# A change to a kernel

A Trainium2 kernel in raw Bass. Each change is traced through the code before it is run; then its result is given, and at the end why.

## The inputs

From the reference program:

~~~python
kernel_name = 'mk_hybrid_d1_jaxref_r8_3efc69'
~~~

The reference program's inputs, by name, type and shape:

~~~text
L0_attn_a_x: float32 [16, 256, 128]
L0_attn_a_Wq: float32 [128, 128]
L0_attn_a_bq: float32 [128]
L0_attn_a_Wk: float32 [128, 128]
L0_attn_a_bk: float32 [128]
L0_attn_a_Wv: float32 [128, 128]
L0_attn_a_bv: float32 [128]
L0_attn_a_Wo: float32 [128, 128]
L0_attn_a_bo: float32 [128]
L0_attn_a_nrope_freq: float32 [1]
L0_attn_b_attn_w: float32 [384, 128]
L0_attn_b_attn_b: float32 [384]
L0_attn_b_out_w: float32 [128, 128]
L0_attn_b_out_b: float32 [128]
L0_ffn_w1_w: float32 [512, 128]
L0_ffn_w1_s: float32 [512]
L0_ffn_w2_w: float32 [512, 128]
L0_ffn_w2_s: float32 [512]
L0_ffn_h1_w: float32 [512, 512]
L0_ffn_h1_s: float32 [512]
L0_ffn_h2_w: float32 [512, 512]
L0_ffn_h2_s: float32 [512]
L0_ffn_w3_w: float32 [128, 512]
L0_ffn_w3_s: float32 [128]
~~~

## The kernel

This version passes the check below. Parts that the changes do not touch are left out, as marked.

~~~python
from contextlib import ExitStack
import concourse.bass as bass
import numpy as np
from concourse import mybir
F32 = mybir.dt.float32
F32R = mybir.dt.float32r
BF16 = mybir.dt.bfloat16
I32 = mybir.dt.int32
ALU = mybir.AluOpType
ACT = mybir.ActivationFunctionType
AX = mybir.AxisListType
P = 128
B, T, E = 16, 256, 128
SEQS = 2
TOK = SEQS * T
TILES = TOK // P
BLOCKS = B * T // TOK
HID = 512
KC = HID // P
WCOLS = 2 * HID + 2 * KC * HID + KC * E
HA, DA = 2, 64
HALF_A = DA // 2
BASE_FREQUENCY, MIN_L = 10000.0, 0.83
SDT_L = (BASE_FREQUENCY - MIN_L * BASE_FREQUENCY) * 2.0
ANGLE_STEP = 2.0 * np.pi / (T - 1)
BELOW_PI = 3.1415925
SCALE_A = DA**-0.5
HB, DB = 16, 8
GROUPS = 4
QUART = P // GROUPS
SCALE_B = DB**-0.5
MASKED = -1e30
EPS = 1e-5
COLS = {}
# ... lines 35 to 37 left out
N_COLS = sum(n for _, n in COLS.values())
ROWS = ("bv", "bo", "w3s", "bv_b", "bo_b")
class Block:
    def __init__(self, pair, odd):
        self.pair, self.odd = pair, odd
        self.t = 2 * pair + odd
    def after(self, n):
        return Block(self.pair + (self.odd + n) // 2, (self.odd + n) % 2)
class Stage:
    def __init__(self, sp, act, dve, pool, pe, done=None):
        self.sp, self.act, self.dve, self.pool, self.pe, self.done = sp, act, dve, pool, pe, done
def build(nc, io, layers=("A", "F", "B", "F")):
    ctx = ExitStack()
    with ctx:
        scope = [ctx]
        def sb(name, shape, dt=F32):
            return scope[-1].enter_context(nc.sbuf_tensor(name, shape, dt))
        def sem(name):
            return ctx.enter_context(nc.semaphore(name))
        banks = [ctx.enter_context(nc.psum_tensor(f"bank{i}", [P, 512], F32)) for i in range(5)]
        banks3 = ctx.enter_context(nc.psum_tensor("banks3", [P, 3, 512], F32))
        X = sb("X", [P, B * T // P, E])
# ... lines 60 to 70 left out
        def col(name, i=0):
            at, _ = COLS[name]
            return cols[:, at + i:at + i + 1]
        def row4(name):
            return rows[:, ROWS.index(name):ROWS.index(name) + 1, :].to_broadcast([P, TILES, E])
        def xblk(t):
            return X[:, bass.ds(TILES * t, TILES), :]
# ... lines 78 to 84 left out
        def sp_load_tables(sp):
            sp.dma_start(cols[:, :], io["cols"]).then_inc(s_in, 16)
            sp.dma_start(X[:, 0:TILES, :], x_dram[:, 0:TILES, :]).then_inc(s_x0, 16)
            sp.dma_start(rows[:, :, :], io["rows"].rearrange("p (r e) -> p r e", e=E)).then_inc(s_in, 16)
        def pool_constants(pool):
            nc.gpsimd.memset(eps_t[:, :], EPS).then_inc(s_const, 1)
            nc.gpsimd.memset(mhalf[:, :], -0.5).then_inc(s_const, 1)
            nc.gpsimd.memset(ident[:, :], 0.0).then_inc(s_const, 1)
            pool.wait_ge(s_const, 3)
            nc.gpsimd.affine_select(out=ident[:, :], in_=ident[:, :], compare_op=ALU.not_equal, fill=1.0,
                                    base=0, pattern=[[-1, P]], channel_multiplier=1).then_inc(s_const, 1)
        CONSTANTS = 4
        class Norm:
            def __init__(self, layer):
                self.stats = sem(f"{layer}_ln_stats")
                self.moments = sem(f"{layer}_ln_moments")
                self.veps = sem(f"{layer}_ln_variance_eps")
                self.rstd = sem(f"{layer}_ln_rstd")
                self.xn = sem(f"{layer}_xn_ready")
                self.read = sem(f"{layer}_xn_transposed")
# ... lines 105 to 117 left out
            def pool(self, pool, b):
                t = b.t
                pool.wait_ge(self.moments, TILES * (t + 1))
                nc.gpsimd.tensor_tensor(veps[:, :], mv[:, :, 1], eps_t[:, :], ALU.add).then_inc(self.veps, 1)
                pool.wait_ge(self.veps, t + 1)
                pool.wait_ge(self.xn, TILES * t)
                nc.gpsimd.tensor_tensor(rstd[:, :], veps[:, :], mhalf[:, :], ALU.pow).then_inc(self.rstd, 1)
            def pe(self, pe, b, bank):
                pe.wait_ge(self.xn, TILES * (b.t + 1))
                for s in range(TILES):
                    last = nc.tensor.transpose(bank[:, s * P:(s + 1) * P], xn[:, s, :], ident[:, :])
                last.then_inc(self.read, 1)
        def mm(out, lhsT, rhs, start=True, stop=True):
            return nc.tensor.matmul(out, lhsT, rhs, start=start, stop=stop)
        def project(bank, w, xT):
            return mm(bank[:, :], w, xT)
        def token_major(bank, xT, w):
            for s in range(TILES):
                last = mm(bank[:, s * P:(s + 1) * P], xT[:, s * P:(s + 1) * P], w)
            return last
        def tiles_of(bank):
            return bank[:, :].rearrange("p (s e) -> p s e", s=TILES)
        def wait(engine, semaphore, value):
            if not isinstance(value, int) or value > 0:
                engine.wait_ge(semaphore, value)
        def run_odd(engine, body):
            body(engine, Block(0, 0), False, True)
            with engine.Fori(0, BLOCKS // 2 - 1) as i:
                body(engine, Block(i, 1), True, True)
                body(engine, Block(i + 1, 0), True, True)
            body(engine, Block(BLOCKS // 2 - 1, 1), True, False)
        def attention_a(x_ready_before):
            wA = sb("wA", [P, 6, E])
            WQ, WQR, WK, WKR, WV, WO = range(6)
            C = sb("cosines", [P, T])
            S = sb("sines", [P, T])
# ... lines 154 to 202 left out
            def sp_program(sp):
                sp.dma_start(wA[:, :, :], io["wA"].rearrange("p (w e) -> p w e", e=E)).then_inc(s_w, 16)
                sp.dma_start(X[:, TILES:, :], x_dram[:, TILES:, :]).then_inc(s_x1, 16)
            UNITS = SEQS * HA
            def unit(n):
                return n // HA, n % HA
            def pool_tables(pool):
                nc.gpsimd.iota(posi[:, :], pattern=[[1, T]], base=0, channel_multiplier=0).then_inc(s_tab, 1)
                pool.wait_ge(s_in, 32)
                pool.wait_ge(s_tabd, 3)
                nc.gpsimd.tensor_tensor(tcol[:, 3:4], tcol[:, 2:3], col("exponent"), ALU.pow).then_inc(s_tab, 1)
            def act_tables(act):
                act.wait_ge(s_in, 32)
                nc.scalar.activation(tcol[:, 0:1], col("freq"), ACT.Exp, scale=-1.0).then_inc(s_taba, 1)
                act.wait_ge(s_tabd, 6)
                nc.scalar.activation(tab[1][:, :], tab[0][:, :], ACT.Sin).then_inc(s_taba, 1)
                nc.scalar.activation(tab[2][:, :], tab[3][:, :], ACT.Sin).then_inc(s_taba, 1)
            def dve_tables(dve):
# ... lines 221 to 225 left out
                nc.vector.tensor_scalar(tcol[:, 2:3], tcol[:, 4:5], SDT_L, MIN_L * BASE_FREQUENCY,
                                        ALU.mult, ALU.add).then_inc(s_tabd, 1)
                dve.wait_ge(s_tab, 2)
                nc.vector.tensor_copy(tab[1][:, :], posi[:, :]).then_inc(s_tabd, 1)
# ... lines 230 to 234 left out
                nc.vector.tensor_scalar(tab[3][:, :], tab[2][:, :], -1.0, float(np.pi / 2),
                                        ALU.mult, ALU.add).then_inc(s_tabd, 1)
                dve.wait_ge(s_taba, 3)
                nc.vector.tensor_tensor(tab[0][:, :], tab[1][:, :], tab[2][:, :], ALU.mult).then_inc(s_tabd, 1)
# ... lines 239 to 245 left out
            def pe_T(pe, n):
                pe.wait_ge(s_ro, 2 * n.t)
                norm.pe(pe, n, misc[0])
# ... lines 249 to 278 left out
            def pe_probT(pe, b, n):
                pe.wait_ge(s_no, UNITS * b.t + n + 1)
                if n >= 2:
                    pe.wait_ge(s_pc, UNITS * b.t + n - 1)
                for kc in range(2):
                    for qt in range(2):
                        last = nc.tensor.transpose(pT_bank[n % 2][:, kc * T + qt * P:kc * T + (qt + 1) * P],
                                                   prob[n % 2][:, qt, kc * P:(kc + 1) * P], ident[:, :])
                last.then_inc(s_pt, 1)
            def pe_pv(pe, b, n):
                s, h = unit(n)
                pe.wait_ge(s_pc, UNITS * b.t + n + 1)
                if n == 0:
                    pe.wait_ge(s_oc, b.t)
                    pe.wait_ge(s_vr, b.t + 1)
                for kc in range(2):
                    last = mm(o_bank[64 * h:64 * h + 64, s * T:(s + 1) * T],
                              v[b.odd][:, 2 * s + kc, 64 * h:64 * h + 64], probT[n % 2][:, kc, :],
                              start=kc == 0, stop=kc == 1)
                last.then_inc(s_pv, 1)
            def pe_out(pe, b):
                pe.wait_ge(s_oc, b.t + 1)
                pe.wait_ge(s_done, b.t)
                token_major(y_bank, oT, wA[:, WO, :]).then_inc(s_y, 1)
# ... lines 303 to 329 left out
            def pe_program(pe):
                pe.wait_ge(s_const, CONSTANTS)
                pe.wait_ge(s_w, 16)
                first = Block(0, 0)
                norm.pe(pe, first, misc[0])
                for which in ("q", "qr", "k", "kr", "v"):
                    pe_proj(pe, first, which)
                run_odd(pe, pe_body)
            def act_xT(act, n):
                act.wait_ge(norm.read, n.t + 1)
                nc.scalar.activation(xnT[n.odd][:, :], misc[0][:, :], ACT.Copy).then_inc(s_xT, 1)
            def act_exp(act, b, n):
                act.wait_ge(s_nm, UNITS * b.t + n + 1)
                if n >= 2:
                    act.wait_ge(s_pt, UNITS * b.t + n - 1)
                for qt in range(2):
                    last = nc.scalar.activation(prob[n % 2][:, qt, :], score[n % 2][:, qt * T:(qt + 1) * T], ACT.Exp,
                                                bias=nm[n % 2][:, qt:qt + 1], scale=SCALE_A,
                                                accum_out=total[n % 2][:, qt:qt + 1])
                last.then_inc(s_ex, 1)
            def act_probT(act, b, n):
                act.wait_ge(s_pt, UNITS * b.t + n + 1)
                if n >= 2:
                    act.wait_ge(s_pv, UNITS * b.t + n - 1)
                nc.scalar.activation(probT[n % 2][:, :, :], pT_bank[n % 2][:, :].rearrange("p (k q) -> p k q", k=2),
                                     ACT.Copy).then_inc(s_pc, 1)
            def act_body(act, b, before, more):
                act_exp(act, b, 0)
                act_exp(act, b, 1)
                act_probT(act, b, 0)
                if more:
                    act_xT(act, b.after(1))
                act_exp(act, b, 2)
                act_probT(act, b, 1)
                act_exp(act, b, 3)
                act_probT(act, b, 2)
                act_probT(act, b, 3)
            def act_program(act):
                act_xT(act, Block(0, 0))
                nc.scalar.preload_act_table(ACT.Exp)
                run_odd(act, act_body)
            def as_seqs(ap):
                return ap.rearrange("p (s t) -> p s t", s=SEQS)
            def dve_rope(dve, n, which):
                t = n.t
                k = which in ("k", "kr")
                if which in ("q", "k"):
                    dve.wait_ge(s_k if k else s_q, t + 1)
                    dve.wait_ge(s_ro, 2 * t + k)
                    nc.vector.scalar_tensor_tensor(
                        out=as_seqs(straight[:, :]), in0=as_seqs(misc[1][:, :]), scalar=col("bk" if k else "bq"),
                        in1=C[:, :].unsqueeze(1).to_broadcast([P, SEQS, T]), op0=ALU.add, op1=ALU.mult).then_inc(s_st, 1)
                else:
                    dve.wait_ge(s_kr if k else s_qr, t + 1)
                    nc.vector.scalar_tensor_tensor(
                        out=as_seqs(turned[:, :]), in0=as_seqs(misc[0][:, :]), scalar=col("bkr" if k else "bqr"),
                        in1=S[:, :].unsqueeze(1).to_broadcast([P, SEQS, T]), op0=ALU.add, op1=ALU.mult).then_inc(s_tu, 1)
            def dve_v(dve, n):
                dve.wait_ge(s_v, n.t + 1)
                nc.vector.tensor_tensor(v[n.odd][:, :, :], tiles_of(misc[1]), row4("bv"), ALU.add).then_inc(s_vr, 1)
            def dve_max(dve, b, n):
                dve.wait_ge(s_sc, UNITS * b.t + n + 1)
                nc.vector.reduce_max(mx[n % 2][:, :], score[n % 2][:, :].rearrange("p (q k) -> p q k", q=2),
                                     AX.X).then_inc(s_mx, 1)
                dve.wait_ge(s_mx, UNITS * b.t + n + 1)
                nc.vector.tensor_scalar_mul(nm[n % 2][:, :], mx[n % 2][:, :], -SCALE_A).then_inc(s_nm, 1)
            def dve_normalise(dve, b, n):
                dve.wait_ge(s_ex, UNITS * b.t + n + 1)
                nc.vector.reciprocal(inv[n % 2][:, :], total[n % 2][:, :]).then_inc(s_in_, 1)
                dve.wait_ge(s_in_, UNITS * b.t + n + 1)
                for qt in range(2):
                    last = nc.vector.tensor_scalar_mul(prob[n % 2][:, qt, :], prob[n % 2][:, qt, :],
                                                       inv[n % 2][:, qt:qt + 1])
                last.then_inc(s_no, 1)
            def dve_body(dve, b, before, more):
# ... lines 405 to 415 left out
                dve_normalise(dve, b, 2)
                if more:
                    dve_rope(dve, n, "qr")
                    dve_rope(dve, n, "k")
                dve_normalise(dve, b, 3)
                if more:
                    dve_rope(dve, n, "kr")
                dve.wait_ge(s_pv, UNITS * (b.t + 1))
                dve.wait_ge(s_y, b.t)
                nc.vector.tensor_copy(oT[:, :], o_bank[:, :]).then_inc(s_oc, 1)
                if more:
                    dve_v(dve, n)
                dve.wait_ge(s_y, b.t + 1)
                dve.wait_ge(s_bo, b.t + 1)
                nc.vector.tensor_tensor(xblk(b.t), tiles_of(y_bank), xblk(b.t), ALU.add).then_inc(s_done, 1)
            def dve_program(dve):
                first = Block(0, 0)
                dve.wait_ge(s_x0, 16)
                norm.dve(dve, first, True)
                dve.wait_ge(s_tr, 2)
                for which in ("q", "qr", "k", "kr"):
                    dve_rope(dve, first, which)
                dve_v(dve, first)
                dve.wait_ge(s_x1, 16)
                run_odd(dve, dve_body)
            def pool_rope(pool, n):
                t = n.t
                for k, (out, have) in enumerate(((qT, 1), (kT, 2))):
                    pool.wait_ge(s_st, 2 * t + have)
                    pool.wait_ge(s_tu, 2 * t + have)
                    nc.gpsimd.tensor_tensor(out[n.odd][:, :], straight[:, :], turned[:, :], ALU.add).then_inc(s_ro, 1)
            def pool_body(pool, b, before, more):
                if more:
                    norm.pool(pool, b.after(1))
                nc.gpsimd.tensor_tensor(xblk(b.t), xblk(b.t), row4("bo"), ALU.add).then_inc(s_bo, 1)
                if more:
                    pool_rope(pool, b.after(1))
            def pool_program(pool):
                first = Block(0, 0)
                norm.pool(pool, first)
                pool_rope(pool, first)
                run_odd(pool, pool_body)
            return Stage(done=s_done, sp=[sp_program], act=[act_tables, act_program],
                                   dve=[dve_tables, dve_program], pool=[pool_tables, pool_program], pe=[pe_program])
        ffn = {}
        def ffn_weights():
            whi = sb("whi", [P, WCOLS], F32R)
            wlo = sb("wlo", [P, WCOLS], F32R)
            piece = 704
            stage = sb("w_stage", [P, 2, piece])
            s_w = [sem(f"f_weights_loaded{i}") for i in range(2)]
            s_hi = sem("f_weights_hi")
            s_lo = sem("f_weights_lo")
            sc = sb("f_scales", [P, 2, KC])
            s_sc = sem("f_scales_ready")
            n = WCOLS // piece
            some = sb("f_lo_in_piece", [P, WCOLS // piece])
            some_row = sb("f_lo_in_row", [P, 1])
            ones = sb("f_ones", [P, 1])
            flag = sb("f_lo_anywhere", [1, 1], I32)
            s_sm = sem("f_lo_counted")
            s_cnt = sem("f_lo_summed")
            s_all = sem("f_lo_total")
            s_flag = sem("f_lo_flag_ready")
            def sp_split(sp):
                for i in range(n):
                    if i >= 2:
                        sp.wait_ge(s_sm, i - 1)
                    sp.dma_start(stage[:, i % 2, :], io["wF"][:, i * piece:(i + 1) * piece]).then_inc(s_w[i % 2], 16)
            def pool_split(pool):
                for i in range(n):
                    at = slice(i * piece, (i + 1) * piece)
                    pool.wait_ge(s_hi, i + 1)
                    nc.gpsimd.tensor_tensor(wlo[:, at], stage[:, i % 2, :], whi[:, at].bitcast(F32),
                                            ALU.subtract).then_inc(s_lo, 1)
            def act_split(act):
                for i in range(n):
                    act.wait_ge(s_w[i % 2], 16 * (i // 2 + 1))
                    nc.scalar.activation(whi[:, i * piece:(i + 1) * piece], stage[:, i % 2, :],
                                         ACT.Copy).then_inc(s_hi, 1)
            def dve_split(dve):
                dve.wait_ge(s_in, 32)
                s1, s2 = COLS["s1"][0], COLS["s2"][0]
                nc.vector.tensor_scalar_mul(sc[:, 0, :], cols[:, s1:s1 + KC], 0.5).then_inc(s_sc, 1)
                dve.wait_ge(s_sc, 1)
                nc.vector.tensor_tensor(sc[:, 1, :], sc[:, 0, :], cols[:, s2:s2 + KC], ALU.mult).then_inc(s_sc, 1)
                for i in range(n):
                    dve.wait_ge(s_lo, i + 1)
                    nc.vector.tensor_scalar(stage[:, i % 2, :], wlo[:, i * piece:(i + 1) * piece].bitcast(F32), 0.0, None,
                                            ALU.not_equal, ALU.add, accum_out=some[:, i:i + 1]).then_inc(s_sm, 1)
                nc.vector.memset(ones[:, :], 1.0).then_inc(s_sc, 1)
                dve.wait_ge(s_sm, n)
                nc.vector.reduce_sum(some_row[:, :], some[:, :], AX.X).then_inc(s_cnt, 1)
                dve.wait_ge(s_all, 1)
                nc.vector.tensor_copy(flag[:, :], banks[0][0:1, 0:1]).then_inc(s_flag, 1)
            def pe_split(pe):
                pe.wait_ge(s_cnt, 1)
                pe.wait_ge(s_sc, 3)
                mm(banks[0][0:1, 0:1], some_row[:, :], ones[:, :]).then_inc(s_all, 1)
            ffn.update(flag=flag, s_flag=s_flag, whi=whi, wlo=wlo, s_lo=s_lo, n=n, sc=sc, s_sc=s_sc)
            at = 0
            for name, k, m in (("w1", 1, HID), ("w2", 1, HID), ("h1", KC, HID), ("h2", KC, HID), ("w3", KC, E)):
                ffn[name] = [w[:, at:at + k * m].rearrange("p (k m) -> p k m", k=k) for w in (whi, wlo)]
                at += k * m
            return Stage(sp=[sp_split], act=[act_split], dve=[dve_split], pool=[pool_split], pe=[pe_split])
        def feed_forward(layer, x_before):
            F = layer
            ffn["xn"] = [[sb(f"{F}_xn_{part}{i}", [P, TOK], F32R) for i in range(2)] for part in ("hi", "lo")]
            ffn["h"] = [[sb(f"{F}_h_{part}{i}", [P, KC, TOK], F32R) for i in range(2)] for part in ("hi", "lo")]
            ffn["g1"] = [sb(f"{F}_g1_{part}", [P, KC, TOK], F32R) for part in ("hi", "lo")]
            ffn["g2"] = [sb(f"{F}_g2_{part}", [P, KC, TOK], F32R) for part in ("hi", "lo")]
            ffn["th"] = [sb(f"{F}_tanh{i}", [P, TOK]) for i in range(2)]
            ffn["u"] = [sb(f"{F}_gate{i}", [P, TOK]) for i in range(2)]
            ffn["hf"] = [sb(f"{F}_hidden{i}", [P, TOK]) for i in range(2)]
            ffn["gf"] = [sb(f"{F}_gelu{i}", [P, TOK]) for i in range(2)]
            ffn["y"] = sb(f"{F}_y", [P, TILES, E])
            norm = Norm(F)
            xhi, xlo = ffn["xn"]
            hhi, hlo = ffn["h"]
            g1hi, g1lo = ffn["g1"]
# ... lines 536 to 556 left out
            GENERAL = ((0, 0), (0, 1), (1, 0))
            WHOLE = ((0, 0), (0, 1))
            def product(out, w, x, kcs, sl, parts):
                terms = [(w[i][:, kc, sl], x[j][kc]) for kc in range(kcs) for i, j in parts]
                for n, (l, r) in enumerate(terms):
                    last = mm(out, l, r, start=n == 0, stop=n == len(terms) - 1)
                return last
            def pe_gate(pe, n, c, parts):
                t = n.t
                if c == 0:
                    pe.wait_ge(s_xlo, t + 1)
                    pe.wait_ge(s_xhi, t + 1)
                x = [[xhi[n.odd][:, :]], [xlo[n.odd][:, :]]]
                if c >= 2:
                    pe.wait_ge(s_hf[c % 2], 2 * t + c // 2)
                sl = slice(c * P, (c + 1) * P)
                product(a_bank[c % 2][:, :], ffn["w1"], x, 1, sl, parts)
                product(b_bank[c % 2][:, :], ffn["w2"], x, 1, sl, parts).then_inc(s_ab, 1)
            def pe_hidden(pe, b, second, parts, beside=None):
                t = b.t
                x = (g1hi, g1lo) if second else (hhi[b.odd], hlo[b.odd])
                w = ffn["h2" if second else "h1"]
                ready = s_glo if second else s_hlo
                for slot in range(2):
                    pe.wait_ge(ready[slot], 4 * t + 2 if second else 2 * t + 2)
                x = [[x[j][:, kc, :] for kc in range(KC)] for j in range(2)]
                for c in range(KC):
# ... lines 584 to 588 left out
            def pe_down(pe, b, parts):
                t = b.t
                for slot in range(2):
                    pe.wait_ge(s_glo[slot], 4 * t + 4)
                for s in range(TILES):
                    terms = [((g2hi, g2lo)[j][:, kc, s * P:(s + 1) * P], ffn["w3"][i][:, kc, :]) for kc in range(KC)
                             for i, j in parts]
                    for n, (l, r) in enumerate(terms):
                        last = mm(y_bank[:, s * P:(s + 1) * P], l, r, start=n == 0, stop=n == len(terms) - 1)
                last.then_inc(s_y, 1)
            def pe_blocks(pe, parts):
                def body(pe, b, before, one, two):
                    n1, n2 = b.after(1), b.after(2)
                    pe_hidden(pe, b, False, parts, (lambda c: pe_gate(pe, n1, c, parts)) if one else None)
                    if before:
                        if not one:
                            pe.wait_ge(s_ys, b.t - 1)
                        pe_down(pe, b.after(-1), parts)
                    pe_hidden(pe, b, True, parts, (lambda c: norm.pe(pe, n2, t_bank) if c == 2 else None) if two else None)
# ... lines 608 to 613 left out
            def pe_program(pe):
                if x_before is not None:
                    pe.wait_ge(x_before, BLOCKS)
                pe.wait_ge(ffn["s_lo"], ffn["n"])
                pe.wait_ge(ffn["s_flag"], 1)
                norm.pe(pe, Block(0, 0), t_bank)
                with pe.If(pe.value_load(ffn["flag"][0:1, 0:1], min_val=0, max_val=P * WCOLS) > 0):
                    pe_blocks(pe, GENERAL)
                with pe.Else():
                    pe_blocks(pe, WHOLE)
            def act_xhi(act, n):
                act.wait_ge(norm.read, n.t + 1)
                nc.scalar.activation(xhi[n.odd][:, :], t_bank[:, :], ACT.Copy).then_inc(s_xhi, 1)
            def act_tanh(act, n, c):
                act.wait_ge(s_ab, KC * n.t + c + 1)
                act.wait_ge(s_hf[c % 2], 2 * n.t + c // 2)
                nc.scalar.activation(th[c % 2][:, :], a_bank[c % 2][:, :], ACT.Tanh,
                                     scale=sc[:, 0, c:c + 1]).then_inc(s_th, 1)
            def act_gelu(act, b, second, c):
                hi = g2hi if second else g1hi
                act.wait_ge(s_z, 2 * KC * b.t + KC * second + c + 1)
                act.wait_ge(s_glo[c % 2], 4 * b.t + 2 * second + c // 2)
                scale = col("h2s" if second else "h1s", c)
                nc.scalar.activation(gf[c % 2][:, :], z_bank[c % 2], ACT.Gelu, scale=scale).then_inc(s_gf, 1)
                nc.scalar.activation(hi[:, c, :], z_bank[c % 2], ACT.Gelu, scale=scale).then_inc(s_ghi[c % 2], 1)
            def act_body(act, b, before, one, two):
                n1, n2 = b.after(1), b.after(2)
                for c in range(KC):
                    act_gelu(act, b, False, c)
                    if one:
                        act_tanh(act, n1, c)
                for c in range(KC):
                    act_gelu(act, b, True, c)
                    if two and c == 2:
                        act_xhi(act, n2)
            def act_program(act):
                act_xhi(act, Block(0, 0))
                act.wait_ge(ffn["s_sc"], 2)
                nc.scalar.preload_act_table(ACT.Gelu)
                for c in range(KC):
                    act_tanh(act, Block(0, 0), c)
                act_xhi(act, Block(0, 1))
                run_two(act, act_body)
            def dve_xlo(dve, n):
                dve.wait_ge(s_xhi, n.t + 1)
                nc.vector.tensor_tensor(xlo[n.odd][:, :], t_bank[:, :], xhi[n.odd][:, :].bitcast(F32),
                                        ALU.subtract).then_inc(s_xlo, 1)
            def dve_gates(dve, n):
                t = n.t
                for c in range(KC):
                    slot = c % 2
                    dve.wait_ge(s_th, KC * t + c + 1)
                    nc.vector.scalar_tensor_tensor(out=uu[slot][:, :], in0=th[slot][:, :], scalar=1.0,
                                                   in1=a_bank[slot][:, :], op0=ALU.add, op1=ALU.mult).then_inc(s_u, 1)
                    dve.wait_ge(s_u, KC * t + c + 1)
                    dve.wait_ge(s_hlo[slot], 2 * t + c // 2)
# ... lines 670 to 673 left out
            def dve_down(dve, b):
                dve.wait_ge(s_y, b.t + 1)
                nc.vector.tensor_tensor(y[:, :, :], tiles_of(y_bank), row4("w3s"), ALU.mult).then_inc(s_ys, 1)
                dve.wait_ge(s_ys, b.t + 1)
                nc.vector.tensor_tensor(xblk(b.t), y[:, :, :], xblk(b.t), ALU.add).then_inc(s_done, 1)
            def dve_body(dve, b, before, one, two):
                n1, n2 = b.after(1), b.after(2)
                if one:
# ... lines 682 to 689 left out
            def dve_program(dve):
                if x_before is not None:
                    dve.wait_ge(x_before, BLOCKS)
                else:
                    dve.wait_ge(s_x0, 16)
                    dve.wait_ge(s_x1, 16)
                norm.dve(dve, Block(0, 0), True)
                dve_xlo(dve, Block(0, 0))
                dve.wait_ge(s_in, 32)
                dve_gates(dve, Block(0, 0))
                norm.dve(dve, Block(0, 1), False)
                dve_xlo(dve, Block(0, 1))
                run_two(dve, dve_body)
                dve.wait_ge(s_done, BLOCKS - 1)
                dve_down(dve, Block(BLOCKS // 2 - 1, 1))
            def pool_hlo(pool, n, c):
                pool.wait_ge(s_hhi, KC * n.t + c + 1)
                nc.gpsimd.tensor_tensor(hlo[n.odd][:, c, :], hf[c % 2][:, :], hhi[n.odd][:, c, :].bitcast(F32),
                                        ALU.subtract).then_inc(s_hlo[c % 2], 1)
            def pool_glo(pool, b, second, c):
                hi, lo = (g2hi, g2lo) if second else (g1hi, g1lo)
                pool.wait_ge(s_gf, 2 * KC * b.t + KC * second + c + 1)
                pool.wait_ge(s_ghi[c % 2], 4 * b.t + 2 * second + c // 2 + 1)
                nc.gpsimd.tensor_tensor(lo[:, c, :], gf[c % 2][:, :], hi[:, c, :].bitcast(F32),
                                        ALU.subtract).then_inc(s_glo[c % 2], 1)
            def pool_body(pool, b, before, one, two):
                for c in range(KC):
                    pool_glo(pool, b, False, c)
                    if one:
                        pool_hlo(pool, b.after(1), c)
                for c in range(KC):
                    if two and c == 1:
                        norm.pool(pool, b.after(2))
                    pool_glo(pool, b, True, c)
            def pool_program(pool):
                norm.pool(pool, Block(0, 0))
                for c in range(KC):
                    pool_hlo(pool, Block(0, 0), c)
                norm.pool(pool, Block(0, 1))
                run_two(pool, pool_body)
            return Stage(done=s_done, sp=[], act=[act_program], dve=[dve_program], pool=[pool_program],
                                   pe=[pe_program])
        def attention_b(x_before):
            wB = sb("wB", [P, 4, E])
            WQ, WK, WV, WO = range(4)
            REP = 2 * DB
            ident_b = sb("b_ident", [P, P], BF16)
# ... lines 737 to 751 left out
            SLOTS = QUART // DB
            q_dram = [nc.dram_tensor(f"b_q_dram{i}", (HB, SLOTS, DB, TOK), F32) for i in range(2)]
            k_dram = [nc.dram_tensor(f"b_k_dram{i}", (HB, SLOTS, DB, TOK), F32) for i in range(2)]
            o_dram = nc.dram_tensor("b_o_dram", (GROUPS, P, TOK), F32)
# ... lines 756 to 788 left out
            UNITS = SEQS * HB
            STEPS = SEQS * GROUPS
            LOADS = 16 * (1 + GROUPS)
            P1_AT = {(0, 0): 0, (0, 1): 1, (1, 0): 2, (2, 0): 3, (2, 1): 4, (3, 0): 5, (4, 0): 6, (5, 0): 7}
            def group(n):
                return n // SEQS, n % SEQS
            def pe_T(pe, n):
                wait(pe, s_nm, n.t - 1)
                norm.pe(pe, n, misc)
            def pe_q(pe, n):
                pe.wait_ge(s_xT, n.t + 1)
                project(misc, wB[:, WQ, :], xnT[n.odd][:, :]).then_inc(s_q, 1)
            def pe_k(pe, n):
                pe.wait_ge(s_lo, 2 * n.t + 1)
                project(misc, wB[:, WK, :], xnT[n.odd][:, :]).then_inc(s_k, 1)
            def pe_v(pe, n, ks):
                pe.wait_ge(s_lo, ks)
                token_major(misc, xnT[n.odd], wB[:, WV, :]).then_inc(s_v, 1)
            def pe_out(pe, b):
                pe.wait_ge(s_on, b.t + 2)
                token_major(misc, oTn, wB[:, WO, :]).then_inc(s_y, 1)
            def pe_first(pe, m, n):
                g, s = group(n)
                if s == 0:
                    pe.wait_ge(s_ld[g][m.odd], LOADS * (m.pair + 1))
                pe.wait_ge(s_red, STEPS * m.t + n)
                at = s * T
# ... lines 816 to 824 left out
            def pe_maxT(pe, m):
                pe.wait_ge(s_mx, 4 * (m.t + 1))
                for tile in range(TILES):
                    last = nc.tensor.transpose(misc[0:HB, tile * P:(tile + 1) * P], mx[:, tile, :, :], ident[:, :])
                last.then_inc(s_mt, 1)
            def pe_second(pe, b, n, j):
                g, s = group(n)
                u = GROUPS * n + j
                slot = j % 2
                wait(pe, s_ex, UNITS * b.t + u - 1)
                at = s * T
                k, q = kz[b.odd][:, g * GROUPS + j, :], qs[b.odd][:, g, :]
                mm(second_pass[slot][:, 0:T], k[:, at:at + P], q[:, at:at + T])
                mm(second_pass[slot][:, T:T + P], k[:, at + P:at + T], q[:, at + P:at + T]).then_inc(s_p2, 1)
            def pe_values(pe, b, n):
                g, s = group(n)
# ... lines 841 to 850 left out
                last.then_inc(s_pv[n % 2], 1)
            def pe_body(pe, b, before, one, two):
                n1, n2 = b.after(1), b.after(2)
                for n in range(STEPS):
                    if n == 0:
                        pe.wait_ge(s_ml[b.odd], 16 * GROUPS * (b.pair + 1))
                    pe_second(pe, b, n, 0)
                    pe_second(pe, b, n, 1)
# ... lines 859 to 885 left out
            def pe_program(pe):
                pe.wait_ge(s_w, 16)
                if x_before is not None:
                    pe.wait_ge(x_before, BLOCKS)
# ... lines 890 to 893 left out
                for n in (b0, b1):
                    if n is b1:
                        pe.wait_ge(s_lo, 2)
                    norm.pe(pe, n, misc)
                    pe_q(pe, n)
# ... lines 899 to 906 left out
            def act_xT(act, n):
                act.wait_ge(norm.read, n.t + 1)
                nc.scalar.activation(xnT[n.odd][:, :], misc[:, :], ACT.Copy).then_inc(s_xT, 1)
            def act_hi(act, n, k):
                act.wait_ge(s_k if k else s_q, n.t + 1)
                wait(act, s_st[1 - n.odd], 96 * (n.pair + n.odd))
                nc.scalar.activation(split["k_hi" if k else "q_hi"][:, :], misc[:, :], ACT.Identity,
                                     bias=col("bk_b" if k else "bq_b")).then_inc(s_hi, 1)
            def act_exp(act, b, n, j):
                u = GROUPS * n + j
                act.wait_ge(s_p2, UNITS * b.t + u + 1)
                if j == 0:
                    act.wait_ge(s_pv[n % 2], STEPS // 2 * b.t + n // 2)
                nc.scalar.activation(prob[u % (2 * GROUPS)][:, :, :],
                                     second_pass[j % 2][:, 0:3 * P].rearrange("p (c q) -> p c q", c=3), ACT.Exp,
                                     scale=SCALE_B).then_inc(s_ex, 1)
            def act_out(act, b, n):
                g, s = group(n)
                act.wait_ge(s_pv[n % 2], STEPS // 2 * b.t + n // 2 + 1)
                if n == 0:
                    act.wait_ge(s_os, 16 * b.t)
                nc.scalar.activation(o_sb[:, g, s * T:(s + 1) * T], o_bank[n % 2][:, 0:T], ACT.Copy)\
                    .then_inc(s_oc[n % 2], 1)
# ... lines 930 to 956 left out
            def act_program(act):
                for n in (Block(0, 0), Block(0, 1)):
                    act_xT(act, n)
                    act_hi(act, n, 0)
                    act_hi(act, n, 1)
                act_max(act, Block(0, 0))
                nc.scalar.preload_act_table(ACT.Exp)
                run_two(act, act_body)
            def dve_lo(dve, n, k):
                dve.wait_ge(s_hi, 2 * n.t + k + 1)
                hi, lo = (split[("k_" if k else "q_") + part] for part in ("hi", "lo"))
                nc.vector.scalar_tensor_tensor(out=lo[:, :], in0=misc[:, :], scalar=col("bk_b" if k else "bq_b"),
                                               in1=hi[:, :].bitcast(F32), op0=ALU.add,
                                               op1=ALU.subtract).then_inc(s_lo, 1)
            def dve_v(dve, n):
                dve.wait_ge(s_v, n.t + 1)
                nc.vector.tensor_tensor(
                    va[n.odd][:, :, :, 0:DB], misc[:, :].rearrange("p (s h d) -> p s h d", s=TILES, h=HB),
                    row4("bv_b").rearrange("p s (h d) -> p s h d", h=HB), ALU.add).then_inc(s_vr, 1)
            def dve_first(dve, m, n):
                g, s = group(n)
                dve.wait_ge(s_p1, STEPS * m.t + n + 1)
                if n == 0:
                    dve.wait_ge(s_mx, 4 * m.t)
                nc.vector.reduce_max(seg[:, g, s, :], first_pass[:, :, :].rearrange("p b (c k) -> p (b c) k", c=4),
                                     AX.X).then_inc(s_red, 1)
            def dve_max(dve, m):
                dve.wait_ge(s_red, STEPS * (m.t + 1))
                dve.wait_ge(s_mt, m.t)
                for s in range(SEQS):
                    nc.vector.tensor_copy(mx[:, 2 * s, :, :].rearrange("p j g -> p g j"),
                                          seg[:, :, s, 0:GROUPS]).then_inc(s_mx, 1)
                    nc.vector.reduce_max(mx[:, 2 * s + 1, :, :].rearrange("p j g -> p g j"),
                                         seg[:, :, s, GROUPS:].rearrange("p g (j c) -> p g j c", c=2),
                                         AX.X).then_inc(s_mx, 1)
            def dve_out(dve, b):
                dve.wait_ge(s_ol, 32 * (b.t + 1))
                nc.vector.reciprocal(inv[:, :], den[:, :]).then_inc(s_inv, 1)
                dve.wait_ge(s_inv, b.t + 1)
                nc.vector.tensor_tensor(oTn[:, :], oT[:, :], inv[:, :], ALU.mult).then_inc(s_on, 1)
            def dve_down(dve, b):
                dve.wait_ge(s_y, b.t + 1)
                dve.wait_ge(s_bo, b.t + 1)
                nc.vector.tensor_tensor(xblk(b.t), tiles_of(misc), xblk(b.t), ALU.add).then_inc(s_done, 1)
            def dve_body(dve, b, before, one, two):
                n1, n2 = b.after(1), b.after(2)
                if two:
# ... lines 1004 to 1021 left out
            def dve_program(dve):
                if x_before is not None:
                    dve.wait_ge(x_before, BLOCKS)
                nc.vector.memset(constant_rows[0], 0.0).then_inc(s_c, 1)
                nc.vector.memset(constant_rows[1], 0.0).then_inc(s_c, 1)
                for i in range(2):
                    nc.vector.memset(kz[i][:, :, :].bitcast(F32), 0.0).then_inc(s_c, 1)
                    nc.vector.memset(va[i][:, :, :, DB:], 1.0).then_inc(s_c, 1)
                dve.wait_ge(s_c, 6)
                nc.vector.memset(den[0:1, :], 1.0).then_inc(s_c, 1)
                for i in range(2):
                    nc.vector.memset(o_bank[i][:, :], 0.0).then_inc(s_c, 1)
                dve.sem_inc(s_on, 1)
                if x_before is None:
                    dve.wait_ge(s_x0, 16)
                    dve.wait_ge(s_x1, 16)
                    dve.wait_ge(s_in, 32)
                for n in (Block(0, 0), Block(0, 1)):
                    norm.dve(dve, n, n.t == 0)
                    dve_lo(dve, n, 0)
                    dve_lo(dve, n, 1)
                dve_v(dve, Block(0, 0))
                for n in range(STEPS):
                    dve_first(dve, Block(0, 0), n)
                dve_max(dve, Block(0, 0))
                run_two(dve, dve_body)
                dve_out(dve, Block(BLOCKS // 2 - 1, 1))
                dve_down(dve, Block(BLOCKS // 2 - 1, 1))
            def pool_mask(pool, b, n):
                for j in range(GROUPS):
                    u = GROUPS * n + j
                    pr = prob[u % (2 * GROUPS)][:, 0:3:2, :]
                    pool.wait_ge(s_ex, UNITS * b.t + u + 1)
                    pool.sem_inc(s_turn, 1)
                    nc.gpsimd.affine_select(out=pr, in_=pr, compare_op=ALU.is_ge, fill=0.0, base=0,
                                            pattern=[[0, 2], [1, P]], channel_multiplier=-1).then_inc(s_ms, 1)
            def pool_body(pool, b, before, one, two):
                if two:
                    norm.pool(pool, b.after(2))
                if before:
                    nc.gpsimd.tensor_tensor(xblk(b.t - 1), xblk(b.t - 1), row4("bo_b"), ALU.add).then_inc(s_bo, 1)
                for n in range(STEPS):
                    pool_mask(pool, b, n)
            def pool_program(pool):
                if x_before is not None:
                    pool.wait_ge(x_before, BLOCKS)
                nc.gpsimd.memset(ident_b[:, :], 0.0).then_inc(s_cp, 1)
                nc.gpsimd.memset(mask[:, :, :], 0.0).then_inc(s_cp, 1)
                pool.wait_ge(s_cp, 2)
                nc.gpsimd.affine_select(out=ident_b[:, :], in_=ident_b[:, :], compare_op=ALU.not_equal, fill=1.0,
                                        base=0, pattern=[[-1, P]], channel_multiplier=1).then_inc(s_cp, 1)
                nc.gpsimd.affine_select(out=mask[:, :, :], in_=mask[:, :, :], compare_op=ALU.is_ge, fill=MASKED,
                                        base=0, pattern=[[0, GROUPS], [-1, P]], channel_multiplier=1).then_inc(s_cp, 1)
                norm.pool(pool, Block(0, 0))
                norm.pool(pool, Block(0, 1))
                run_two(pool, pool_body)
                t = BLOCKS - 1
                nc.gpsimd.tensor_tensor(xblk(t), xblk(t), row4("bo_b"), ALU.add).then_inc(s_bo, 1)
            def value(sp, v):
                return v if isinstance(v, int) else sp.snap(v)
            def rows_values(sp, n):
                return {"q_lo": value(sp, 2 * n.t + 1), "k_lo": value(sp, 2 * n.t + 2),
                        "loaded": value(sp, LOADS * n.pair), "stored": value(sp, 96 * (n.pair + 1)),
                        "used": [value(sp, UNITS * (n.t - 2) + SEQS * GROUPS * (g + 1)) for g in range(GROUPS)]}
            def sp_rows(sp, n, v, fresh):
                if not fresh:
                    for g in range(GROUPS):
                        sp.wait_ge(s_ld[g][n.odd], v["loaded"])
                for name, dram, parts in (("q", q_dram, ("hi", "lo", "hi")), ("k", k_dram, ("hi", "hi", "lo"))):
                    sp.wait_ge(s_lo, v[f"{name}_lo"])
                    for c, part in enumerate(parts):
                        sp.dma_start(dram[n.odd].ap()[:, c, :, :], split[f"{name}_{part}"][:, :].bitcast(F32))\
# ... lines 1094 to 1105 left out
            def out_values(sp, b):
                return {"copied": value(sp, STEPS // 2 * (b.t + 1)), "stored": value(sp, 16 * (b.t + 1)),
                        "read": value(sp, b.t + 1)}
            def sp_out(sp, b, v):
                for slot in range(2):
                    sp.wait_ge(s_oc[slot], v["copied"])
                sp.dma_start(o_dram.ap().rearrange("g p t -> p g t"), o_sb[:, :, :]).then_inc(s_os, 16)
                sp.wait_ge(s_os, v["stored"])
                sp.wait_ge(s_on, v["read"])
                view = o_dram.ap().rearrange("g (j r) t -> (g j) r t", r=QUART)
                sp.dma_start(oT[:, :], view[:, 0:DB, :]).then_inc(s_ol, 16)
                sp.dma_start(den[:, :], view[:, DB:REP, :]).then_inc(s_ol, 16)
            def sp_body(sp, b, before, one, two):
                out_at = out_values(sp, b.after(-1)) if before else None
                rows_at = rows_values(sp, b.after(2)) if two else None
                if before:
                    sp_out(sp, b.after(-1), out_at)
                if two:
                    sp_rows(sp, b.after(2), rows_at, False)
            def sp_program(sp):
                if x_before is not None:
                    sp.wait_ge(x_before, BLOCKS)
                sp.dma_start(wB[:, :, :], io["wB"].rearrange("p (w e) -> p w e", e=E)).then_inc(s_w, 16)
                sp.wait_ge(s_c, 7)
                for i in range(2):
# ... lines 1131 to 1139 left out
            return Stage(done=s_done, sp=[sp_program], act=[act_program], dve=[dve_program],
                                   pool=[pool_program], pe=[pe_program])
        def run_two(engine, body):
            last = BLOCKS // 2 - 1
            body(engine, Block(0, 0), False, True, True)
            with engine.Fori(0, last - 1) as i:
                body(engine, Block(i, 1), True, True, True)
                body(engine, Block(i + 1, 0), True, True, True)
            body(engine, Block(last - 1, 1), True, True, True)
            body(engine, Block(last, 0), True, True, False)
            body(engine, Block(last, 1), True, False, False)
        def sp_load_rest(sp):
            sp.dma_start(X[:, TILES:, :], x_dram[:, TILES:, :]).then_inc(s_x1, 16)
        def sp_store(sp):
            for t in range(BLOCKS):
                sp.wait_ge(done, t + 1)
                at = slice(TILES * t, TILES * (t + 1))
                sp.dma_start(out_dram[:, at, :], X[:, at, :]).then_inc(s_out, 16)
            sp.wait_ge(s_out, 16 * BLOCKS)
        stages, done = [], None
        split = ffn_weights()
        for k, kind in enumerate(layers):
            if kind == "F" and split not in stages:
                stages.append(split)
            scope.append(ExitStack())
            stages.append(attention_a(done) if kind == "A" else attention_b(done) if kind == "B"
                          else feed_forward(f"f{k}", done))
            done = stages[-1].done
            scope.pop().close()
        block = ctx.enter_context(nc.Block())
        @block.sync
        def _(sp):
            sp_load_tables(sp)
            if layers[0] != "A":
                sp_load_rest(sp)
            for stage in stages:
                for program in stage.sp:
                    program(sp)
            sp_store(sp)
        @block.scalar
        def _(act):
            for stage in stages:
                for program in stage.act:
                    program(act)
        @block.vector
        def _(dve):
            for stage in stages:
                for program in stage.dve:
                    program(dve)
        @block.gpsimd
        def _(pool):
            pool_constants(pool)
            for stage in stages:
                for program in stage.pool:
                    program(pool)
        @block.tensor
        def _(pe):
            for stage in stages:
                for program in stage.pe:
                    program(pe)
def host_layout(d):
    f = np.float32
    a = {k: np.asarray(v) for k, v in d.items()}
    A = lambda n: a["L0_attn_a_" + n]
# ... lines 1204 to 1206 left out
    io = {"x": A("x").reshape(B * T, E)}
# ... lines 1208 to 1227 left out
def kernel(**inputs):
    import concourse.bacc as bacc
    from concourse.bass_utils import run_bass_kernel_spmd
    arrays = {f"in_{k}": v for k, v in host_layout(inputs).items()}
    nc = bacc.Bacc("TRN2", target_bir_lowering=False, num_devices=1)
    io = {k[3:]: nc.dram_tensor(k, v.shape, F32, kind="ExternalInput").ap() for k, v in arrays.items()}
    io["out"] = nc.dram_tensor("y", (B * T, E), F32, kind="ExternalOutput").ap()
    build(nc, io)
    r = run_bass_kernel_spmd(nc, [arrays], core_ids=[0])
    return r.results[0]["y"].reshape(B, T, E)
~~~

## The check

Each version is built for the chip and then run in the instruction-level simulator with its race detector on. The run must end, and the outputs must be finite and agree with the reference within bounds. A version can fail by a data race, a semaphore race, a deadlock, NaN or inf, wrong values, a read of memory that it has not written, or a refusal by the build. The simulator fills memory that was never written with NaN and refuses most reads of bytes that still belong to an earlier tile.

## Change 1, to the kernel above

~~~diff
--- before.py
+++ after.py
@@ -364,6 +364,7 @@
                 act_exp(act, b, 3)
                 act_probT(act, b, 2)
                 act_probT(act, b, 3)
+                ffn["beside"]["act"](act, b)
             def act_program(act):
                 act_xT(act, Block(0, 0))
                 nc.scalar.preload_act_table(ACT.Exp)
@@ -428,6 +429,7 @@
                 dve.wait_ge(s_y, b.t + 1)
                 dve.wait_ge(s_bo, b.t + 1)
                 nc.vector.tensor_tensor(xblk(b.t), tiles_of(y_bank), xblk(b.t), ALU.add).then_inc(s_done, 1)
+                ffn["beside"]["dve"](dve, b)
             def dve_program(dve):
                 first = Block(0, 0)
                 dve.wait_ge(s_x0, 16)
@@ -450,6 +452,7 @@
                 nc.gpsimd.tensor_tensor(xblk(b.t), xblk(b.t), row4("bo"), ALU.add).then_inc(s_bo, 1)
                 if more:
                     pool_rope(pool, b.after(1))
+                ffn["beside"]["pool"](pool, b)
             def pool_program(pool):
                 first = Block(0, 0)
                 norm.pool(pool, first)
@@ -477,47 +480,60 @@
             s_cnt = sem("f_lo_summed")
             s_all = sem("f_lo_total")
             s_flag = sem("f_lo_flag_ready")
+            def sp_piece(sp, b, fresh):
+                if not fresh:
+                    sp.wait_ge(s_sm, b.t - 1)
+                sp.dma_start(stage[:, b.odd, :], io["wF"][:, bass.ds(piece * b.t, piece)]).then_inc(s_w[b.odd], 16)
             def sp_split(sp):
-                for i in range(n):
-                    if i >= 2:
-                        sp.wait_ge(s_sm, i - 1)
-                    sp.dma_start(stage[:, i % 2, :], io["wF"][:, i * piece:(i + 1) * piece]).then_inc(s_w[i % 2], 16)
-            def pool_split(pool):
-                for i in range(n):
-                    at = slice(i * piece, (i + 1) * piece)
-                    pool.wait_ge(s_hi, i + 1)
-                    nc.gpsimd.tensor_tensor(wlo[:, at], stage[:, i % 2, :], whi[:, at].bitcast(F32),
-                                            ALU.subtract).then_inc(s_lo, 1)
-            def act_split(act):
-                for i in range(n):
-                    act.wait_ge(s_w[i % 2], 16 * (i // 2 + 1))
-                    nc.scalar.activation(whi[:, i * piece:(i + 1) * piece], stage[:, i % 2, :],
-                                         ACT.Copy).then_inc(s_hi, 1)
-            def dve_split(dve):
+                sp_piece(sp, Block(0, 0), True)
+                sp_piece(sp, Block(0, 1), True)
+                with sp.Fori(1, n // 2) as i:
+                    sp_piece(sp, Block(i, 0), False)
+                    sp_piece(sp, Block(i, 1), False)
+            def act_piece(act, b):
+                act.wait_ge(s_w[b.odd], 16 * (b.pair + 1))
+                nc.scalar.activation(whi[:, bass.ds(piece * b.t, piece)], stage[:, b.odd, :], ACT.Copy).then_inc(s_hi, 1)
+            def pool_piece(pool, b):
+                at = bass.ds(piece * b.t, piece)
+                pool.wait_ge(s_hi, b.t + 1)
+                nc.gpsimd.tensor_tensor(wlo[:, at], stage[:, b.odd, :], whi[:, at].bitcast(F32),
+                                        ALU.subtract).then_inc(s_lo, 1)
+            def dve_piece(dve, b):
+                dve.wait_ge(s_lo, b.t + 1)
+                nc.vector.tensor_scalar(stage[:, b.odd, :], wlo[:, bass.ds(piece * b.t, piece)].bitcast(F32), 0.0, None,
+                                        ALU.not_equal, ALU.add, accum_out=some[:, bass.ds(b.t, 1)]).then_inc(s_sm, 1)
+            def each(part):
+                def program(engine):
+                    for t in range(n):
+                        part(engine, Block(t // 2, t % 2))
+                return program
+            def dve_scales(dve):
                 dve.wait_ge(s_in, 32)
                 s1, s2 = COLS["s1"][0], COLS["s2"][0]
                 nc.vector.tensor_scalar_mul(sc[:, 0, :], cols[:, s1:s1 + KC], 0.5).then_inc(s_sc, 1)
                 dve.wait_ge(s_sc, 1)
                 nc.vector.tensor_tensor(sc[:, 1, :], sc[:, 0, :], cols[:, s2:s2 + KC], ALU.mult).then_inc(s_sc, 1)
-                for i in range(n):
-                    dve.wait_ge(s_lo, i + 1)
-                    nc.vector.tensor_scalar(stage[:, i % 2, :], wlo[:, i * piece:(i + 1) * piece].bitcast(F32), 0.0, None,
-                                            ALU.not_equal, ALU.add, accum_out=some[:, i:i + 1]).then_inc(s_sm, 1)
                 nc.vector.memset(ones[:, :], 1.0).then_inc(s_sc, 1)
+            def dve_total(dve):
                 dve.wait_ge(s_sm, n)
                 nc.vector.reduce_sum(some_row[:, :], some[:, :], AX.X).then_inc(s_cnt, 1)
                 dve.wait_ge(s_all, 1)
                 nc.vector.tensor_copy(flag[:, :], banks[0][0:1, 0:1]).then_inc(s_flag, 1)
-            def pe_split(pe):
+            def pe_total(pe):
                 pe.wait_ge(s_cnt, 1)
                 pe.wait_ge(s_sc, 3)
                 mm(banks[0][0:1, 0:1], some_row[:, :], ones[:, :]).then_inc(s_all, 1)
+            ffn["beside"] = {"act": act_piece, "dve": dve_piece, "pool": pool_piece}
             ffn.update(flag=flag, s_flag=s_flag, whi=whi, wlo=wlo, s_lo=s_lo, n=n, sc=sc, s_sc=s_sc)
             at = 0
             for name, k, m in (("w1", 1, HID), ("w2", 1, HID), ("h1", KC, HID), ("h2", KC, HID), ("w3", KC, E)):
                 ffn[name] = [w[:, at:at + k * m].rearrange("p (k m) -> p k m", k=k) for w in (whi, wlo)]
                 at += k * m
-            return Stage(sp=[sp_split], act=[act_split], dve=[dve_split], pool=[pool_split], pe=[pe_split])
+            alone = layers[0] != "A"
+            return (Stage(sp=[sp_split], act=[each(act_piece)] if alone else [],
+                          dve=[dve_scales] + ([each(dve_piece)] if alone else []),
+                          pool=[each(pool_piece)] if alone else [], pe=[]),
+                    Stage(sp=[], act=[], dve=[dve_total], pool=[], pe=[pe_total]))
         def feed_forward(layer, x_before):
             F = layer
             ffn["xn"] = [[sb(f"{F}_xn_{part}{i}", [P, TOK], F32R) for i in range(2)] for part in ("hi", "lo")]
@@ -718,7 +734,7 @@
                     if one:
                         pool_hlo(pool, b.after(1), c)
                 for c in range(KC):
-                    if two and c == 1:
+                    if two and c == 0:
                         norm.pool(pool, b.after(2))
                     pool_glo(pool, b, True, c)
             def pool_program(pool):
@@ -1156,11 +1172,11 @@
                 at = slice(TILES * t, TILES * (t + 1))
                 sp.dma_start(out_dram[:, at, :], X[:, at, :]).then_inc(s_out, 16)
             sp.wait_ge(s_out, 16 * BLOCKS)
+        split, split_total = ffn_weights()
         stages, done = [], None
-        split = ffn_weights()
         for k, kind in enumerate(layers):
             if kind == "F" and split not in stages:
-                stages.append(split)
+                stages += [split, split_total]
             scope.append(ExitStack())
             stages.append(attention_a(done) if kind == "A" else attention_b(done) if kind == "B"
                           else feed_forward(f"f{k}", done))
~~~

### Trace

1. Hunks in order, with BLOCKS = 16*256/512 = 8, WCOLS = 1024+4096+512 = 5632 and piece 704, so n = 8.
 - `act_body` of attention A gains a call to `act_piece`: reads `stage`, writes `whi`, waits `s_w`, increments `s_hi`.
 - `dve_body` of A gains `dve_piece`: reads `wlo`, writes `stage` and `some`, waits `s_lo`, increments `s_sm`.
 - `pool_body` of A gains `pool_piece`: reads `stage` and `whi`, writes `wlo`, waits `s_hi`, increments `s_lo`.
 - `ffn_weights`: SP loads become `sp_piece` in a Fori. The split programs become pieces with run-time offsets. The scales and the `ones` memset form `dve_scales`, the sum forms `dve_total`, and PE gets `pe_total`.
 - The return becomes two Stages, with per-engine loops only if `layers[0] != "A"`.
 - Feed-forward `pool_body`: `norm.pool` moves from before `pool_glo(second, 1)` to before `pool_glo(second, 0)`.
 - The stage list takes `split, split_total`.

2. Are all eight pieces handled exactly once? `run_odd` emits Block(0,0), then i = 0..2 with (i,1) and (i+1,0), giving t = 1,2 / 3,4 / 5,6, then Block(3,1), t = 7. With A first, `alone` is False, so nothing repeats a piece. SP issues t = 0 and 1, then `Fori(1, n // 2)` gives i = 1,2,3: t = 2..7. Eight loads, eight of each piece. The last column slice is 704*7 = 4928 to 5632, exactly WCOLS. `some[:, bass.ds(7, 1)]` is the last of 8 columns. Inside `run_odd`'s loop the largest offset is 704*6, ending at 4928. In bounds.

3. Is `ffn["beside"]` set when A's bodies are emitted? `split, split_total = ffn_weights()` runs before the layer loop, and the bodies are emitted in the Block functions at the end. The closure finds it.

4. Can a scope change alias `stage`, `whi` or `wlo` with A's tensors? `ffn_weights()` runs while `scope` holds only `ctx`, as before, and A's scope is pushed afterwards. A's tensors lie elsewhere, so writing `whi` during A touches nothing of A. No tensor is added, so space is unchanged.

5. `stage` slot reuse, by numbers. SP t = 2 waits `s_sm >= 1`; that increment is `dve_piece` t = 0, which waited `s_lo >= 1`, which came from `pool_piece` t = 0 after `s_hi >= 1` from ACT t = 0. So ACT's read, Pool's read and DVE's write of slot 0 are all complete. Middle, t = 5: wait 4, pieces 0..3 counted, slot 1 was piece 3. Last, t = 7: wait 6, piece 5 done. Each holds.

6. Can `s_w[odd]` be met by mixed DMAs? The Trainium skill's DMA page warns that two DMAs in flight on one semaphore can fill each other's count. ACT t = 2 waits 16*(1+1) = 32 on `s_w[0]`. Load 2 is issued only after piece 0's chain, which includes ACT's wait for 16; load 4 is issued only after `s_sm >= 3`, after ACT's wait for 32. One DMA per semaphore is in flight. Closed.

7. Do the new calls close a cycle? At block b, DVE waits Pool's piece b, which waits ACT's piece b, which waits load b, which waits DVE's piece b-2. Before its piece, ACT's printed body for b needs `s_ex`-side work of b: `s_nm`, `s_pt`, `s_pv`, and `norm.read` of b+1. Pool first needs moments of b+1, and then `s_st` and `s_tu` for b+1; these two are produced by `dve_rope(dve, n, ...)` inside DVE's body b before its piece. DVE's piece follows `s_done` of b, which needs `s_bo` of b, issued by Pool before its own piece. PE waits on none of the piece semaphores in A. Some lines of `dve_body` (405 to 415) and of `pe_body` are left out; all printed waits point to the same or an earlier body.

8. Last trip, b = 7: `more` is False, Pool does bo then piece 7 with `s_hi >= 8`. ACT reaches piece 7 after `act_probT(act, b, 3)`. DVE's `s_pv >= 32` needs that probT, which precedes ACT's piece. No cycle.

9. Is SP able to reach the loads early? Its A program is two DMAs with no waits, and `sp_split` follows. Its Fori waits only on `s_sm`. It reaches `sp_store` and B's part later, and A needs neither.

10. The moved `ones` memset: `s_sc` now gets increments 1, 2, 3 back to back on DVE. ACT waits `ffn["s_sc"]` 2 and `pe_total` waits 3. All three increments come from one engine whose queue the Trainium skill's PSUM page calls strict FIFO, and value 2 cannot appear without the tensor_tensor's increment. `ones` is written under `s_sc` 3 before PE reads it. `sc` is read by ACT only after 2. Closed.

11. `dve_total`: `s_sm >= 8` covers every column of `some`. `reduce_sum` then gives `s_cnt`, PE multiplies into `banks[0][0:1, 0:1]`, DVE waits `s_all`. Could ACT still be reading bank 0 from A? `s_sm = 8` implies `s_hi = 8`, which ACT gives after all its A activations. DVE itself is past A. PE's own earlier writes are in order. No bank conflict. Feed-forward then waits `s_lo >= 8` and `s_flag >= 1`; both are reachable, and bank 0 has been read out.

12. Are buffers of A, reused by the feed-forward scope, released without the old split work between them? DVE starts after `x_before >= 8`. `s_done` 8 follows `s_y` 8, `s_bo` 8 and `s_pv` 32. ACT's `xhi` write needs `norm.read`, which follows DVE's new `xn`; Pool's `hlo` write needs `s_hhi`. All stand behind `s_done`. Closed.

13. Operands: Pool's piece uses SBUF only, so its lack of PSUM access does not matter. ACT writes F32R into SBUF as before. Offsets 704*4 bytes are element aligned. The new form is the run-time column start, including `accum_out=some[:, bass.ds(b.t, 1)]`. Dynamic starts appear already as `xblk(b.t)` on DVE and Pool; for an accumulator output the Trainium skill does not say. The emitted copy is otherwise the same instruction.

14. Feed-forward Pool order: `norm.pool(b+2)` now precedes `pool_glo(b, True, 0)`. Its waits are moments 4*(t+3) and xn 4*(t+2). Could DVE's moments for b+2 need second-half glo of b? `dve_down` of b-1 needs `s_y`, which needs `s_glo` at 4*(t-1)+4, earlier pieces. `dve_gates` of b+1 needs `s_hlo` and `s_th`, supplied in Pool's and ACT's first loops. Part of `dve_body` (682 to 689) is left out, but second-half glo of b feeds only `pe_down(b)`, run in PE's body b+1. `veps` and `rstd` keep their waits; the move removes none.

15. Values: the split arithmetic per element is unchanged, and the same eight sums reach the flag, so GENERAL or WHOLE is chosen alike.

16. Weighing: no fault follows from printed lines. The riskiest new access is DVE's and SP's reuse of `stage` across the loops, closed by `sp.wait_ge(s_sm, b.t - 1)`. Residual risk sits in the run-time accumulator offset and the left-out DVE lines. A pass is expected.

Verdict before the run: it passes the check (chance of passing: 87 in 100).

### Result

The version passed the check.

## Why change 1 passed

A near version deadlocked:

~~~text
DeadlockException: Deadlock detected!
simulate(): machine quiescent with 17 timeline(s) still parked — deadlock:
  Core 0: PE waits for SP, SP waits for DVE, DVE waits for PE.
  The program has branches, so an instruction said to be still to come may never run.
  Core 0: PE is stuck at I-5614 (EventSemaphore, just before kernel.py:128): a_weights_loaded (Sem120) is 0 and must be >= 16. SP I-82 (DMACopy, kernel.py:204) would add 16, but comes 6 instructions after I-12014, where SP is stuck.
  Core 0: SP is stuck at I-12014 (FusedRegOps, just before kernel.py:486): f_lo_counted (Sem110) is 0 and must be >= 1. DVE I-2373 (TensorScalarPtr, kernel.py:
~~~

From that version to this one:

~~~diff
--- before.py
+++ after.py
@@ -1174,8 +1174,8 @@
             sp.wait_ge(s_out, 16 * BLOCKS)
         split, split_total = ffn_weights()
-        stages, done = [split], None
+        stages, done = [], None
         for k, kind in enumerate(layers):
-            if kind == "F" and split_total not in stages:
-                stages.append(split_total)
+            if kind == "F" and split not in stages:
+                stages += [split, split_total]
             scope.append(ExitStack())
             stages.append(attention_a(done) if kind == "A" else attention_b(done) if kind == "B"
~~~

The deciding rule comes from the code: SP runs its programs in the order of `stages`, and a blocked wait holds every DMA behind it. The easiest place to break is SP's third load. `sp.wait_ge(s_sm, b.t - 1)` at t = 2 needs `s_sm` at 1, which only DVE's piece 0 gives. That piece now stands at the end of attention A's block 0, after `dve.wait_ge(s_y, b.t + 1)`, so it needs PE's work, and PE's program for A has `pe.wait_ge(s_w, 16)` for `wA` before its first instruction on data.

In this version `stages` starts empty and `stages += [split, split_total]` comes at the first "F". Attention A's `sp_program` therefore comes first, and its two DMAs have no wait before them. `sp_split` follows, and the loop is fed as the blocks advance.

The near version had `[split]` at the head. Its message shows SP stuck with `f_lo_counted` at 0, needing 1, and the `wA` DMACopy I-82 coming 6 instructions later. PE waits for `a_weights_loaded` at 16, DVE waits for PE, and SP waits for DVE. The DVE part of the message is cut off, so which DVE wait is stuck is not shown. The kernel before the change also placed A's loads first.

The trace in hindsight. The forecast was right. Step 9 decided it: "Its A program is two DMAs with no waits, and `sp_split` follows", which is the order the near version broke.

Step 14 is false in "second-half glo of b feeds only `pe_down(b)`". `act_gelu` waits on `s_glo` too: for the second half at c = 2 it needs `s_glo[0]` at 4*b.t + 3, which second-half glo 0 gives. Step 14 also rests on left-out `dve_body` lines of the feed-forward, and step 7 on left-out lines of attention A's `dve_body` and `pe_body`.

The result settles in the simulator the doubt of step 13 about the run-time `accum_out` start and that of step 14 about the earlier `norm.pool`. It settles neither on a chip.

To carry over. When work is moved into another stage's loop, check each queue whose wait now depends on that stage: every load on that queue that the stage needs to reach the awaited increment must be issued before the wait.
